# A change to a kernel

A Trainium2 kernel in raw Bass. Each change is traced through the code before it is run; then its result is given, and at the end why.

## The inputs

The reference program's inputs, by name, type and shape:

~~~text
x: float32 [2, 1024, 256]
ctx_1024: float32 [2, 77, 256]
L0_xattn_w_q: float32 [256, 256]
L0_xattn_w_k: float32 [256, 256]
L0_xattn_w_v: float32 [256, 256]
L0_xattn_w_o: float32 [256, 256]
L0_ffn_gate_w: float32 [8, 256]
L0_ffn_w1: float32 [8, 256, 256]
L0_ffn_w2: float32 [8, 256, 256]
L0_ffn_w3: float32 [8, 256, 256]
L0_ffn_sw1: float32 [256, 256]
L0_ffn_sw2: float32 [256, 256]
L0_ffn_sw3: float32 [256, 256]
L0_ffn_expert_bias: float32 [8]
~~~

## The kernel

This version passes the check below. Parts that the changes do not touch are left out, as marked.

~~~python
import numpy as np
import concourse.bass as bass
from concourse import mybir
F32 = mybir.dt.float32
F32R = mybir.dt.float32r
BF16 = mybir.dt.bfloat16
I32 = mybir.dt.int32
U32 = mybir.dt.uint32
ALU = mybir.AluOpType
ACT = mybir.ActivationFunctionType
AXX = mybir.AxisListType.X
P = 128
BATCH, SEQ, DIM = 2, 1024, 256
KEYS, HEADS = 77, 16
HD = DIM // HEADS
TOKENS = BATCH * SEQ
TILES = TOKENS // P
TILES_PER_BATCH = SEQ // P
KT = DIM // P
EXPERTS, TOPK = 8, 2
# ... lines 21 to 23 left out
BANK_COLS = HEADS_PER_BANK * KEYS
HALF_COLS = HEADS * KEYS // 2
CHUNKS = -(-HEADS * KEYS // P)
WHOLE_CHUNKS, CHUNK_REST = divmod(HEADS * KEYS, P)
PCOLS = CHUNKS * P
VHEADS = 3
# ... lines 30 to 38 stand in the diff
EXPERT, SCORE, ID_EVEN, ID_ODD = DIM, DIM + 2, DIM + 4, DIM + 5
ROW = DIM + 6
ROW_BUFS = 8
LIST_BUFS = 4
RESULTS = TOPK * TOKENS
TILES_B = TOPK * TOKENS // P + EXPERTS - 1
PART = 512
PARTS = (EXPERTS + 1) * EW // PART
PART_ORDER = tuple(range(EXPERTS * EW // PART, PARTS)) + tuple(range(EXPERTS * EW // PART))
# ... lines 48 to 57 stand in the diff
def group_ending(t):
    for g, (first, n) in enumerate(GROUPS):
# ... lines 60 to 74 stand in the diff
    return t.rearrange("p (a b) -> p a b", a=a)
def layer_kernel(nc, x, xt, ctxt, wqt, wkt, wvt, wot, gatet, bias, wffn, out):
    def sb(name, n, dt=F32):
        return nc.alloc_sbuf_tensor(name, [P, n], dt)
    lists = nc.dram_tensor("lists", [EXPERTS * REGION + P, ROW], F32, kind="Internal").ap()
    results = nc.dram_tensor("results", [RESULTS + 2 * P, DIM], F32, kind="Internal").ap()
    resid = sb("resid", TILES * DIM)
    value_rows = nc.dram_tensor("value_rows", [BATCH, HEADS * KEYS, HD], F32, kind="Internal").ap()
    x_t = x2_t = sb("x_t", TILES * DIM)
    rows = sb("rows", ROW_BUFS * ROW)
# ... lines 85 to 95 left out
    wq, attn, attn_t = attn_both[:, :], attn_both[:, 0:DIM], attn_both[:, DIM:2 * DIM]
# ... lines 97 to 104 left out
    ident = sb("ident", P)
# ... lines 106 to 113 left out
    iota_j = sb("iota_j", TILES_B)
    ones_e = sb("ones_e", EXPERTS)
    pad_rows = sb("pad_rows", ROW)
    ids = sb("ids", TILES)
    stats1, mv1, rstd1 = sb("stats1", 6), sb("mv1", 2 * TILES), sb("rstd1", TILES)
# ... lines 119 to 124 stand in the diff
    head_row = sb("head_row", HEADS_PER_BANK)
    v_rows0 = sb("v_rows0", CHUNKS * HD)
# ... lines 127 to 129 left out
    onehot, picked, picked_r = (sb(n, 4 * TOPK * EXPERTS) for n in ("onehot", "picked", "picked_r"))
    chosen, ranks2, dest_f = (sb(n, 4 * TOPK) for n in ("chosen", "ranks2", "dest_f"))
# ... lines 132 to 138 left out
    column_i, row_i = sb("column_i", TILES_B, I32), sb("row_i", TILES_B, I32)
    x2_hi, x2_lo = sb("x2_hi", 2 * DIM, F32R), sb("x2_lo", 2 * DIM, F32R)
    act_s, hid = sb("act_s", DIM), sb("hid", 2 * DIM)
    h_hi, h_lo = sb("h_hi", DIM, F32R), sb("h_lo", DIM, F32R)
# ... lines 143 to 150 left out
    sum_tiles = w_hi[:, 0:TILES * TOPK * DIM].bitcast(F32).rearrange("p (t w) -> p t w", t=TILES)
    psum = nc.alloc_psum_tensor("psum", [P, 8 * BANK], F32)
    bank = [psum[:, n * BANK:(n + 1) * BANK] for n in range(8)]
    o_b, q_b, a_b, r_b = bank[4:8]
    hidden_b, ht_b, y_b = (bank[3], bank[0]), bank[1], bank[2]
# ... lines 156 to 169 left out
    w_in, scat = [s[f"w_in{n}"] for n in range(STAGES)], [s[f"scat{n}"] for n in range(ROW_BUFS)]
    b_in, b_out = [s[f"b_in{n}"] for n in range(LIST_BUFS)], [s["b_out0"], s["b_out1"]]
    c_in = [s[f"c_in{n}"] for n in range(len(SUM_GROUPS))]
    links_of = [2 + 2 * n + 6 for _, n in GROUPS]
    links_before = [sum(links_of[:g]) for g in range(len(GROUPS))]
    with nc.Block() as block:
        @block.sync
        def _(sp):
            x_tiles = x.rearrange("(t p) d -> p t d", p=P)
            resid_tiles = resid[:, :].rearrange("p (t d) -> p t d", d=DIM)
# ... lines 180 to 206 left out
            for e in range(EXPERTS):
                n_rows = sp.value_load(counts_i[0:1, e:e + 1], min_val=0, max_val=TOKENS)
                sp.dma_start(lists[bass.ds(n_rows + e * REGION, P), :], pad_rows[:, :]).then_inc(s["pad_out"], 16)
            sp.wait_ge(s["table_step"], TABLE_LINKS)
            sp.wait_ge(s["pad_out"], 16 * (EXPERTS + 1))
            for n in range(ROW_BUFS):
                sp.wait_ge(scat[n], 16 * TOPK * (TILES // ROW_BUFS))
            for j in range(TILES_B):
                row = sp.value_load(row_i[0:1, j:j + 1], min_val=0, max_val=EXPERTS * REGION)
                need(sp, s["b_t_ps"], j - LIST_BUFS + 1)
                need(sp, s["b_meta"], j - LIST_BUFS + 1)
                sp.dma_start(list_rows[:, cols(j % LIST_BUFS, ROW)],
                             lists[bass.ds(row, P), :]).then_inc(b_in[j % LIST_BUFS], 16)
            for par in range(2):
                sp.wait_ge(b_out[par], 16 * ((TILES_B + 1 - par) // 2))
            token_rows = results[0:RESULTS, :].rearrange("(t k) d -> t (k d)", k=TOPK)
# ... lines 223 to 228 stand in the diff
                     (silu_table, 0.0), (ones_e, 1.0), (minus_half, -0.5), (row_max, 0.0), (v_rows0, 0.0), (act_s, 0.0))
            for t, value in fills:
                pool.memset(t[:, :], value).then_inc(s["filled"], 1)
            pool.memset(probs[:, HEADS * KEYS:PCOLS], 0.0).then_inc(s["filled"], 1)
            for t, pitch, n in ((iota_e, 1, EXPERTS), (iota_m, P, TILES), (iota_j, 1, TILES_B)):
# ... lines 234 to 246 left out
            pool.tensor_tensor(head_mask[:, :], head_of[:, 0:HEADS_PER_BANK], head_of[:, HEADS_PER_BANK:],
                               ALU.add).then_inc(s["masked"], 1)
# ... lines 249 to 256 left out
            for a, b, value in ((0, ROW, 0.0), (EXPERT, EXPERT + TOPK, -1.0)):
                need(pool, s["pads_done"], 1 if a else 0)
# ... lines 259 to 261 left out
                          allow_small_or_imprecise_dtypes=True).then_inc(s["pads_done"], 1)
            def query_scale(t):
# ... lines 264 to 279 stand in the diff
                for k in range(TOPK):
                    n = t * TOPK + k
                    pool.indirect_dma_start(
                        lists, bass.IndirectOffsetOnAxis(ap=dest[:, n:n + 1], axis=0),
                        rows[:, cols(slot, ROW)], None).then_inc(scat[slot], 16)
            def low_parts(i):
                for n in parts_at(i):
                    pool.wait_ge(s["split_hi"], n + 1)
                    for piece in range(PART // PIECE):
                        to = bass.ds(PART_ORDER[n] * PART + piece * PIECE, PIECE)
                        of = bass.ds((n % STAGES) * PART + piece * PIECE, PIECE)
                        pool.tensor_tensor(w_lo[:, to], w_stage[:, of], w_hi[:, to].bitcast(F32),
                                           ALU.subtract).then_inc(s["split_lo"], 1)
# ... lines 293 to 310 stand in the diff
                pool.indirect_dma_start(
                    results, bass.IndirectOffsetOnAxis(ap=place[:, j:j + 1], axis=0),
                    y_rows[:, cols(par)], None).then_inc(b_out[par], 16)
        @block.scalar
        def _(act):
# ... lines 316 to 319 left out
            act.dma_start(bias_b[:, :], bias.partition_broadcast(P)).then_inc(s["bias_in"], 16)
            def copied(to, source, ready, value, done):
                act.wait_ge(s[ready], value)
                act.activation(to, source, ACT.Copy).then_inc(s[done], 1)
            act.wait_ge(s["k_ps"], 1)
# ... lines 325 to 331 stand in the diff
                    act.wait_ge(s["rstd1_done"], i + 1)
                act.activation(v3(probs[:, cols(g, HALF_COLS)], 2),
                               v3(psum[:, 2 * g * BANK:2 * (g + 1) * BANK], 2)[:, :, 0:BANK_COLS],
                               ACT.Exp, scale=rstd1[:, i:i + 1]).then_inc(s["exped"], 1)
# ... lines 336 to 343 left out
            def tokens_t(t):
                copied(x2_t[:, cols(t)], r_b[:, 0:DIM], "t2_ps", t + 1, "t2_out")
            def logits(t):
                g = group_ending(t)
                if g is not None:
                    act.wait_ge(s["gate_ps"], t + 1)
# ... lines 350 to 382 stand in the diff
                                   scale=share[:, j:j + 1]).then_inc(s["b_y"], 1)
            copied(q_hi[:, :], q_b[:, 0:DIM], "q_ps", 1, "q_high")
            copied(v_raw, o_b[0:KEYS, 0:BATCH * DIM], "v_ps", 1, "v_out")
# ... lines 386 to 388 left out
            for i in range(TILES):
                high_parts(i)
                peaks(i)
                exponentials(i, 0)
# ... lines 393 to 429 stand in the diff
            def values(b):
                dve.wait_ge(s[f"v_in{b}"], 32)
                to = v3(vals[:, cols(b, VN * HV)], VN)
                source = v3(v_rows[b], CHUNKS)
                for h in range(VHEADS):
                    tt(to[:, h::VHEADS, 0:HD], source, val_mask[:, h::VHEADS].unsqueeze(2)
                       .to_broadcast([P, CHUNKS, HD]), ALU.mult).then_inc(s["v_done"], 1)
                dve.tensor_copy(to[:, :, HD:HV], val_mask[:, :].unsqueeze(2)).then_inc(s["v_done"], 1)
            def keys(b):
                for half in range(2):
                    for raw, part in ((k_raw_hi, k_hi), (k_raw_lo, k_lo)):
                        tt(v3(part[:, cols(b * 2 + half, BANK_COLS)], HEADS_PER_BANK),
# ... lines 442 to 444 left out
                           ALU.mult).then_inc(s["k_masked"], 1)
            def stats_first(t):
# ... lines 447 to 449 left out
                dve.bn_stats(stats1[:, :], resid[:, cols(t)]).then_inc(s["ln1_step"], 1)
# ... lines 451 to 453 left out
            def stats_variance(t):
                dve.wait_ge(s["ln1_step"], 3 * t + 2)
                ts(ve1[:, t:t + 1], mv1[:, 2 * t + 1:2 * t + 2], EPS, None, ALU.add).then_inc(s["ln1_step"], 1)
            def residual(t):
                x1 = resid[:, cols(t)]
                dve.wait_ge(s["o_ps"], t + 1)
                tt(x1, x1, a_b[:, 0:DIM], ALU.add).then_inc(s["x1_done"], 1)
                dve.wait_ge(s["x1_done"], t + 1)
                dve.bn_stats(stats2[:, :], x1).then_inc(s["ln2_step"], 1)
            def residual_mean(t):
                dve.wait_ge(s["ln2_step"], 3 * t + 1)
                dve.bn_aggr(mv2[:, 2 * t:2 * t + 2], stats2[:, :]).then_inc(s["ln2_step"], 1)
            def residual_variance(t):
                dve.wait_ge(s["ln2_step"], 3 * t + 2)
                ts(ve2[:, t:t + 1], mv2[:, 2 * t + 1:2 * t + 2], EPS, None, ALU.add).then_inc(s["ln2_step"], 1)
            def divided(t):
                heads = v3(o_b[:, 0:HEADS * HV], HEADS)
                dve.wait_ge(s["pv_ps"], t + 1)
                dve.reciprocal(row_inv[:, :].unsqueeze(2), heads[:, :, HD:HV]).then_inc(s["inv_done"], 1)
                dve.wait_ge(s["inv_done"], t + 1)
                tt(v3(attn[:, :], HEADS), heads[:, :, 0:HD],
                   row_inv[:, :].unsqueeze(2).to_broadcast([P, HEADS, HD]), ALU.mult).then_inc(s["normed"], 1)
            def query_low(t):
                dve.wait_ge(s["q_high"], t + 1)
                tt(q_lo[:, :], q_b[:, 0:DIM], q_hi[:, :].bitcast(F32), ALU.subtract).then_inc(s["q_low"], 1)
            def route_choice(g):
                n, done, w = GROUPS[g][1], links_before[g], GROUPS[g][1] * EXPERTS
                step = s["route_step"]
                dve.wait_ge(s["tanh_g"], g + 1)
                if g == 0:
                    dve.wait_ge(s["bias_in"], 16)
                ts(score[:, 0:w], th[:, 0:w], 0.5, 0.5, ALU.mult, ALU.add).then_inc(step, 1)
                dve.wait_ge(step, done + 1)
                tt(v3(ranked[:, 0:w], n), v3(score[:, 0:w], n),
                   bias_b[:, :].unsqueeze(1).to_broadcast([P, n, EXPERTS]), ALU.add).then_inc(step, 1)
                dve.wait_ge(step, done + 2)
                for u in range(n):
                    dve.max(top8[:, cols(u, EXPERTS)], ranked[:, cols(u, EXPERTS)]).then_inc(step, 1)
                for u in range(n):
                    dve.wait_ge(step, done + 3 + u)
                    dve.max_index(top8_i[:, cols(u, EXPERTS)], top8[:, cols(u, EXPERTS)],
                                  ranked[:, cols(u, EXPERTS)]).then_inc(step, 1)
            def route_masks(g):
                first, n = GROUPS[g]
                slot, done, w = first % ROW_BUFS, links_before[g] + 2 + 2 * n, n * EXPERTS
# ... lines 499 to 523 left out
            def ranks_picked(g):
                first, n = GROUPS[g]
                w = n * EXPERTS
                hot = onehot[:, 0:2 * w].rearrange("p (t k e) -> p t k e", t=n, k=TOPK)
                to = picked_r[:, 0:2 * w].rearrange("p (t k e) -> p t k e", t=n, k=TOPK)
                dve.wait_ge(s["rank_ps"], g + 1)
                tt(to, hot, v3(a_b[:, RANK_COL:RANK_COL + w], n).unsqueeze(2)
                   .to_broadcast([P, n, TOPK, EXPERTS]), ALU.mult).then_inc(s["rank_read"], 1)
            def placed(g):
                first, n = GROUPS[g]
                slot, w = first % ROW_BUFS, n * EXPERTS
                meta = rows[:, slot * ROW:(slot + n) * ROW].rearrange("p (t c) -> p t c", t=n)
                to = picked_r[:, 0:2 * w].rearrange("p (t k e) -> p t k e", t=n, k=TOPK)
                dve.tensor_copy(meta[:, :, EXPERT:EXPERT + TOPK], v3(chosen[:, 0:n * TOPK], n)).then_inc(s["place_step"], 1)
                dve.wait_ge(s["rank_read"], g + 1)
                dve.tensor_reduce(v3(ranks2[:, 0:n * TOPK], n), to, axis=AXX, op=ALU.add).then_inc(s["place_step"], 1)
                dve.tensor_copy(meta[:, :, ID_EVEN:ID_ODD + 1],
                                ids[:, first:first + n].unsqueeze(2).to_broadcast([P, n, 2])).then_inc(s["place_step"], 1)
                dve.wait_ge(s["place_step"], 4 * g + 3)
                stt(dest_f[:, 0:n * TOPK], chosen[:, 0:n * TOPK], float(REGION), ranks2[:, 0:n * TOPK],
                    ALU.mult, ALU.add).then_inc(s["place_step"], 1)
                dve.wait_ge(s["place_step"], 4 * g + 4)
                dve.tensor_copy(dest[:, first * TOPK:(first + n) * TOPK],
                                dest_f[:, 0:n * TOPK]).then_inc(s["dest_done"], 1)
# ... lines 548 to 551 left out
            ts(v3(of_head[:, :], HEADS_PER_BANK), head_row[:, :].unsqueeze(2)
               .to_broadcast([P, HEADS_PER_BANK, KEYS]), -1.0, None, ALU.mult).then_inc(s["head_rows"], 1)
            dve.wait_ge(s["k_high"], 1)
            stt(k_raw_lo, r_b[:, 0:2 * BATCH * KEYS], float(HD) ** -0.5, k_raw_hi.bitcast(F32),
                ALU.mult, ALU.subtract).then_inc(s["k_low"], 1)
            dve.wait_ge(s["mean_ps"], 1)
            tt(v3(wq_c[:, :], KT), v3(wq[:, :], KT), a_b[:, 0:DIM].unsqueeze(1).to_broadcast([P, KT, DIM]),
               ALU.subtract).then_inc(s["centred"], 1)
# ... lines 560 to 564 left out
            stats_mean(0)
            stats_variance(0)
# ... lines 567 to 583 stand in the diff
                    stats_first(i + 1)
                    query_low(i + 1)
# ... lines 586 to 589 left out
                    values(0)
# ... lines 591 to 608 stand in the diff
                par = n % 2
# ... lines 610 to 626 stand in the diff
                dve.wait_ge(b_in[buf], 16 * (j // LIST_BUFS + 1))
                a = buf * ROW
                ts(is_mine[:, :], list_rows[:, a + EXPERT:a + EXPERT + TOPK], expert_f[:, j:j + 1], None,
                   ALU.is_equal).then_inc(s["b_mine"], 1)
            def my_share(j):
                a = (j % LIST_BUFS) * ROW
                dve.wait_ge(s["b_mine"], j + 1)
                tt(shares[:, :], is_mine[:, :], list_rows[:, a + SCORE:a + SCORE + TOPK],
                   ALU.mult).then_inc(s["b_share"], 1)
                a += (ID_EVEN, ID_ODD)[j % 2]
                tt(place[:, j:j + 1], list_rows[:, a:a + 1], is_mine[:, 1:2], ALU.add).then_inc(s["b_share"], 1)
                dve.wait_ge(s["b_share"], 2 * (j + 1))
                tt(share[:, j:j + 1], shares[:, 0:1], shares[:, 1:2], ALU.add).then_inc(s["b_meta"], 1)
# ... lines 640 to 690 stand in the diff
            dve.tensor_tensor_scan(end_tile[:, :], ones_e[:, :], n_tiles[:, :], 0.0,
                                   ALU.mult, ALU.add).then_inc(table, 1)
# ... lines 693 to 706 stand in the diff
            ts(before_f[:, :], expert_f[:, :], float(REGION), None, ALU.mult).then_inc(table, 1)
            dve.wait_ge(table, 10)
            stt(row_f[:, :], row_f[:, :], float(P), before_f[:, :], ALU.mult, ALU.add).then_inc(table, 1)
# ... lines 710 to 725 stand in the diff
            def product(to, stationary, moving, start=True, stop=True, group=True):
# ... lines 727 to 730 left out
            def transposed(to, source):
                for kt in range(KT):
                    last = pe.transpose(to[:, cols(kt, P)], source[:, cols(kt, P)], ident[:, :])
                return last
            def values():
                pe.wait_ge(s["wv_in"], 16)
                for b in range(BATCH):
                    for kt in range(KT):
                        last = mm(o_b[0:KEYS, cols(b)], ctx_t[:, cols(kt * BATCH + b, KEYS)], wv[:, cols(kt)],
                                  start=kt == 0, stop=kt == KT - 1)
                last.then_inc(s["v_ps"], 1)
            def queries(t):
# ... lines 743 to 746 left out
                for half in range(2):
                    for kt in range(KT):
                        last = mm(q_b[:, cols(half, P)], wq_c[:, kt * DIM + half * P:kt * DIM + (half + 1) * P],
                                  x_t[:, t * DIM + kt * P:t * DIM + (kt + 1) * P], start=kt == 0, stop=kt == KT - 1)
                last.then_inc(s["q_ps"], 1)
            def scores(t):
# ... lines 753 to 757 left out
                for half in range(2):
                    for r in range(2):
# ... lines 760 to 762 left out
                        last = product(bank[2 * r + half][:, 0:BANK_COLS], q, k, group=False)
# ... lines 764 to 770 stand in the diff
                    pe.wait_ge(s["head_rows"], 2)
                for g in range(4):
                    tile = slice(32 * g, 32 * (g + 1))
                    last = mm(bank[g][:, 0:BANK_COLS], peak_t[tile, :], of_head[tile, :], start=False, stop=True,
                              skip_group_check=True)
                last.then_inc(s["shifted"], 1)
            def probs_transposed(t, lo, hi):
                for c in range(lo, hi):
                    last = pe.transpose(bank[c // 4][:, cols(c % 4, P)], probs[:, cols(c, P)], ident[:, :])
                    if c % 4 == 3 or c == CHUNKS - 1:
                        last.then_inc(s["pt_ps"], 1)
            def attended(t, lo=0, hi=CHUNKS):
# ... lines 783 to 785 left out
                for c in range(lo, hi):
                    if c % 4 == 0:
                        pe.wait_ge(s["pt_out"], 3 * t + c // 4 + 1)
                    last = mm(o_b[:, head_base(c) * HV:(head_base(c) + VHEADS) * HV],
# ... lines 790 to 793 left out
            def attn_transposed(t):
                pe.wait_ge(s["normed"], t + 1)
                need(pe, s["x1_done"], t)
                transposed(a_b, attn).then_inc(s["at_ps"], 1)
            def projected(t):
                if t == 0:
                    pe.wait_ge(s["wo_in"], 16)
                pe.wait_ge(s["at_out"], t + 1)
                for kt in range(KT):
                    last = mm(a_b[:, 0:DIM], attn_t[:, cols(kt, P)], wo[:, cols(kt)],
                              start=kt == 0, stop=kt == KT - 1)
                last.then_inc(s["o_ps"], 1)
            def normed_transposed(t):
                pe.wait_ge(s["xn2_done"], t + 1)
                g = group_of(t)
                if GROUPS[g][0] == t:
                    need(pe, s["tanh_g"], g)
                slot = t % ROW_BUFS
                transposed(r_b, rows[:, slot * ROW:slot * ROW + DIM]).then_inc(s["t2_ps"], 1)
            def gates(t):
                if t == 0:
                    pe.wait_ge(s["gate_in"], 16)
                pe.wait_ge(s["t2_out"], t + 1)
                a = LOGIT_COL + (t - GROUPS[group_of(t)][0]) * EXPERTS
                for kt in range(KT):
                    last = mm(r_b[:, a:a + EXPERTS], x2_t[:, t * DIM + kt * P:t * DIM + (kt + 1) * P],
                              gate[:, cols(kt, EXPERTS)], start=kt == 0, stop=kt == KT - 1)
# ... lines 821 to 827 stand in the diff
                   start=True, stop=False)
                if g:
                    mm(v3(a_b[:, RANK_COL:RANK_COL + w], n), ones[:, :],
                       mask_sum[:, cols(g, EXPERTS)].unsqueeze(1).to_broadcast([P, n, EXPERTS]),
                       start=False, stop=False)
                for u in range(n - 1):
                    left = n - 1 - u
                    last = mm(v3(a_b[:, RANK_COL + (u + 1) * EXPERTS:RANK_COL + w], left), ones[:, :],
                              mask[:, cols(first + u, EXPERTS)].unsqueeze(1).to_broadcast([P, left, EXPERTS]),
                              start=False, stop=u == n - 2)
                last.then_inc(s["rank_ps"], 1)
            def counted():
                mm(r_b[:, COUNT_COL:COUNT_COL + EXPERTS], ones[:, :],
                   mask_sum[:, cols(len(GROUPS), EXPERTS)]).then_inc(s["counts_ps"], 1)
            pe.wait_ge(s["ctx_in"], 16)
            pe.wait_ge(s["wk_in"], 16)
            for half in range(2):
                for kt in range(KT):
                    last = mm(r_b[:, cols(half, BATCH * KEYS)],
# ... lines 847 to 851 left out
            for kt in range(KT):
                last = mm(a_b[:, 0:DIM], mean_of[:, :], wq[:, cols(kt)], start=kt == 0, stop=kt == KT - 1)
            last.then_inc(s["mean_ps"], 1)
# ... lines 855 to 857 left out
            for i in range(TILES):
                scores(i)
                if live(i - 1):
                    attended(i - 1, 0, VALUE_SPLIT)
# ... lines 862 to 864 left out
                peaks(i)
# ... lines 866 to 878 stand in the diff
                    attn_transposed(i - 1)
# ... lines 880 to 896 stand in the diff
                for kt in range(KT):
                    last = product(hidden_b[par], [v[:, cols(par * KT + kt, P)] for v in (x2_hi, x2_lo)],
                                   [v[:, bass.ds(column + kt * UP, UP)] for v in (w_hi, w_lo)],
# ... lines 900 to 945 stand in the diff
    n = w_t.shape[-1]
    return np.ascontiguousarray(w_t.reshape(KT, P, n).transpose(1, 0, 2).reshape(P, KT * n))
def kernel(**inputs):
# ... lines 949 to 954 left out
    def expert(w1, w3, w2):
# ... lines 956 to 958 left out
    shared = expert(a["ffn_sw1"], a["ffn_sw3"], a["ffn_sw2"])
# ... lines 960 to 978 left out
~~~

## The check

Each version is built for the chip and then run in the instruction-level simulator with its race detector on. The run must end, and the outputs must be finite and agree with the reference within bounds. A version can fail by a data race, a semaphore race, a deadlock, NaN or inf, wrong values, a read of memory that it has not written, or a refusal by the build. The simulator fills memory that was never written with NaN and refuses most reads of bytes that still belong to an earlier tile. The race detector takes semaphore waits and drains, with what follows from them, as order. Queue order serves between TensorE's matmuls and transposes, except in the row-tile case below; on another engine it does not order a compute instruction's write after an earlier compute instruction's read, whatever the distance. It also counts as data races, when nothing orders them, two engines on one PSUM bank and 32-partition quadrant, reads included; two matmuls from different row tiles of one tiling mode into one bank and quadrant; and two Pool instructions in which different Q7 cores both read or both write the same 16 partitions, the cores being counted from each operand's start partition. A wait on an engine's compute instruction covers its earlier compute instructions. Most reads of SBUF or PSUM bytes last written under another tensor's name are refused, padding included.

## Change 1, to the kernel above

~~~diff
--- before.py
+++ after.py
@@ -30,9 +30,9 @@
 VN = CHUNKS * VHEADS
 VW = VHEADS * HD
 HV = HD + 1
-VALUE_SPLIT = 7
-SPLIT_FROM = 2
-SCATTER_LAG = 9
+VALUE_SPLIT = 8
+SPLIT_FROM, SPLIT_PARTS = 2, 3
+SCATTERS = {9: (0,), 10: (1,), 11: (2, 3), 13: (4, 5), 14: (6, 7, 8), 15: (9,)}
 UP = 2 * DIM
 EW = KT * UP + KT * DIM
 REGION = TOKENS + P
@@ -48,10 +48,13 @@
 SHARED_PARTS = EW // PART
 STAGES = 4
 PIECE = 256
-GROUPS = ((0, 4), (4, 4), (8, 3), (11, 3), (14, 2))
-SUM_GROUPS = [(t, 2) for t in range(0, 14, 2)] + [(14, 1), (15, 1)]
+GROUPS = ((0, 4), (4, 4), (8, 2), (10, 2), (12, 2), (14, 2))
+EARLY = 9
+ITEMS = TILES + TILES_B
+LAST_EXPERT = EARLY + TILES_B - 1
+SUM_GROUPS = ((0, 2), (2, 2), (4, 2), (6, 2), (8, 1), (9, 2), (11, 2), (13, 2), (15, 1))
 LOGIT_COL, COUNT_COL = DIM, DIM + 32
-RANK_COL = DIM
+RANK_COL, PEAK_COL = DIM, DIM + P
 TABLE_LINKS = 13
 def head_base(c):
     return min(P * c // KEYS, HEADS - VHEADS)
@@ -60,15 +63,26 @@
         if first + n - 1 == t:
             return g
     return None
+def placed_in(i):
+    for g, (first, n) in enumerate(GROUPS):
+        if first + n - 1 + (5 if n == 4 else 4) == i:
+            return g
+    return None
 def group_of(t):
     return max(g for g, (first, _) in enumerate(GROUPS) if first <= t)
+def shared_tile(n):
+    if n < EARLY:
+        return n
+    return n - TILES_B if n > LAST_EXPERT else None
+def shared_before(n):
+    return min(n, EARLY) + max(n - LAST_EXPERT - 1, 0)
 def need(eng, semaphore, value):
     if value > 0:
         eng.wait_ge(semaphore, value)
 def live(t):
     return 0 <= t < TILES
 def parts_at(i):
-    return [n for n in range(PARTS) if n // 2 + SPLIT_FROM == i]
+    return [n for n in range(PARTS) if n // SPLIT_PARTS + SPLIT_FROM == i]
 def cols(n, width=DIM):
     return bass.ds(n * width, width)
 def v3(t, a):
@@ -119,6 +133,7 @@
     ve1, ve2 = sb("ve1", TILES), sb("ve2", TILES)
     minus_half = sb("minus_half", 1)
     stats2, mv2, rstd2 = sb("stats2", 6), sb("mv2", 2 * TILES), sb("rstd2", TILES)
+    shift2 = sb("shift2", TILES)
     q_hi, q_lo = sb("q_hi", DIM, F32R), sb("q_lo", DIM, F32R)
     row_max, row_inv = sb("row_max", P), sb("row_inv", HEADS)
     peak_t, of_head = sb("peak_t", P, F32R), sb("of_head", BANK_COLS, F32R)
@@ -223,6 +238,11 @@
             token_tiles = token_rows.rearrange("(t p) w -> p t w", p=P)
             for n, (t, tiles) in enumerate(SUM_GROUPS):
                 sp.dma_start(sum_tiles[:, t:t + tiles, :], token_tiles[:, t:t + tiles, :]).then_inc(c_in[n], 16)
+            out_tiles = out.rearrange("(t p) d -> p t d", p=P)
+            for n, (t, tiles) in enumerate(SUM_GROUPS):
+                sp.wait_ge(s["c_sum"], n + 1)
+                sp.dma_start(out_tiles[:, t:t + tiles, :], resid_tiles[:, t:t + tiles, :]).then_inc(s["c_out"], 16)
+            sp.wait_ge(s["c_out"], 16 * len(SUM_GROUPS))
         @block.gpsimd
         def _(pool):
             fills = ((ident, 0.0), (head_of, 1.0), (mean_of, 1.0 / DIM), (val_mask, 1.0), (upper, 1.0), (ones, 1.0),
@@ -264,16 +284,13 @@
                 pool.wait_ge(s["ln1_step"], 3 * (t + 1))
                 pool.tensor_tensor(rstd1[:, t:t + 1], ve1[:, t:t + 1], minus_half[:, :],
                                    ALU.pow).then_inc(s["rstd1_done"], 1)
-            def normed_rows(t):
-                slot = t % ROW_BUFS
+            def norm_scale(t):
                 pool.wait_ge(s["ln2_step"], 3 * (t + 1))
                 pool.tensor_tensor(rstd2[:, t:t + 1], ve2[:, t:t + 1], minus_half[:, :],
                                    ALU.pow).then_inc(s["rstd2_done"], 1)
-                pool.wait_ge(s["rstd2_done"], t + 1)
-                need(pool, scat[slot], 16 * TOPK * (t // ROW_BUFS))
-                pool.tensor_scalar(rows[:, slot * ROW:slot * ROW + DIM], resid[:, cols(t)],
-                                   mv2[:, 2 * t:2 * t + 1], rstd2[:, t:t + 1],
-                                   ALU.subtract, ALU.mult).then_inc(s["xn2_done"], 1)
+                pool.wait_ge(s["rstd2_done"], 2 * t + 1)
+                pool.tensor_tensor(shift2[:, t:t + 1], mv2[:, 2 * t:2 * t + 1], rstd2[:, t:t + 1],
+                                   ALU.mult).then_inc(s["rstd2_done"], 1)
             def scatter(t):
                 slot = t % ROW_BUFS
                 pool.wait_ge(s["dest_done"], group_of(t) + 1)
@@ -293,18 +310,20 @@
             query_scale(0)
             for i in range(TILES):
                 if live(i - 2):
-                    normed_rows(i - 2)
-                if i >= SCATTER_LAG:
-                    scatter(i - SCATTER_LAG)
-                low_parts(i)
+                    norm_scale(i - 2)
                 if live(i + 1):
                     query_scale(i + 1)
-            scatter(TILES - SCATTER_LAG)
-            normed_rows(TILES - 2)
-            scatter(TILES - SCATTER_LAG + 1)
-            normed_rows(TILES - 1)
-            for t in range(TILES - SCATTER_LAG + 2, TILES):
-                scatter(t)
+                for t in SCATTERS.get(i, ()):
+                    scatter(t)
+                low_parts(i)
+            norm_scale(TILES - 2)
+            scatter(10)
+            scatter(11)
+            scatter(12)
+            norm_scale(TILES - 1)
+            scatter(13)
+            scatter(14)
+            scatter(15)
             for j in range(TILES_B):
                 par = j % 2
                 pool.wait_ge(s["b_y"], j + 1)
@@ -325,7 +344,7 @@
             act.activation(k_raw_hi, r_b[:, 0:2 * BATCH * KEYS], ACT.Copy,
                            scale=float(HD) ** -0.5).then_inc(s["k_high"], 1)
             def peaks(i):
-                copied(peak_t[:, :], q_b[:, DIM:DIM + P], "peak_ps", i + 1, "peak_out")
+                copied(peak_t[:, :], a_b[:, PEAK_COL:PEAK_COL + P], "peak_ps", i + 1, "peak_out")
             def exponentials(i, g):
                 if g == 0:
                     act.wait_ge(s["shifted"], i + 1)
@@ -350,33 +369,39 @@
                     n = GROUPS[g][1] * EXPERTS
                     act.activation(th[:, 0:n], r_b[:, LOGIT_COL:LOGIT_COL + n], ACT.Tanh,
                                    scale=0.5).then_inc(s["tanh_g"], 1)
+            def normed_rows(t):
+                slot = t % ROW_BUFS
+                act.wait_ge(s["rstd2_done"], 2 * t + 2)
+                need(act, scat[slot], 16 * TOPK * (t // ROW_BUFS))
+                act.activation(rows[:, slot * ROW:slot * ROW + DIM], resid[:, cols(t)], ACT.Identity,
+                               scale=rstd2[:, t:t + 1], bias=shift2[:, t:t + 1]).then_inc(s["xn2_done"], 1)
             def x_high(n):
-                par = n % 2
-                if n < TILES:
+                par, t = n % 2, shared_tile(n)
+                if t is not None:
                     need(act, s["b_h_ps"], n - 1)
-                    source = x2_t[:, cols(n)]
+                    source = x2_t[:, cols(t)]
                 else:
-                    act.wait_ge(s["b_t_ps"], n - TILES + 1)
+                    act.wait_ge(s["b_t_ps"], n - EARLY + 1)
                     source = q_b[:, 0:DIM]
                 act.activation(x2_hi[:, cols(par)], source, ACT.Copy).then_inc(s["b_x_high"], 1)
             def silu(n):
                 act.wait_ge(s["b_h_ps"], n + 1)
                 need(act, s["b_hid"], n)
                 gates = hidden_b[n % 2][:, 0:DIM]
-                if n < TILES:
+                if shared_tile(n) is not None:
                     act.activation(act_s[:, :], gates, ACT.Silu).then_inc(s["b_silu"], 1)
                 else:
-                    j = n - TILES
+                    j = n - EARLY
                     act.wait_ge(s["b_meta"], j + 1)
                     act.activation(act_s[:, :], gates, ACT.Silu, scale=share[:, j:j + 1]).then_inc(s["b_silu"], 1)
             def step_b(n):
                 copied(h_hi[:, :], ht_b[:, 0:DIM], "b_ht_ps", n + 1, "b_h_high")
-                if n + 3 < TILES + TILES_B:
+                if n + 3 < ITEMS:
                     x_high(n + 3)
-                if n + 2 < TILES + TILES_B:
+                if n + 2 < ITEMS:
                     silu(n + 2)
-                if n >= TILES:
-                    j = n - TILES
+                if shared_tile(n) is None:
+                    j = n - EARLY
                     act.wait_ge(s["b_y_ps"], n + 1)
                     need(act, b_out[j % 2], (j - j % 2) * 8)
                     act.activation(y_rows[:, cols(j % 2)], y_b[:, 0:DIM], ACT.Copy,
@@ -393,37 +418,36 @@
                 exponentials(i, 1)
                 if live(i + 1):
                     copied(q_hi[:, :], q_b[:, 0:DIM], "q_ps", i + 2, "q_high")
+                if i == TILES - 1:
+                    x_high(0)
+                    x_high(1)
                 if live(i - 2):
-                    tokens_t(i - 2)
+                    normed_rows(i - 2)
                 probs_out(i, 0)
                 if live(i - 1):
                     copied(attn_t[:, :], a_b[:, 0:DIM], "at_ps", i, "at_out")
                 probs_out(i, 1)
                 probs_out(i, 2)
                 if live(i - 2):
+                    tokens_t(i - 2)
                     logits(i - 2)
-                if i == TILES - 1:
-                    x_high(0)
-                    x_high(1)
             silu(0)
+            normed_rows(TILES - 2)
             x_high(2)
             silu(1)
+            copied(attn_t[:, :], a_b[:, 0:DIM], "at_ps", TILES, "at_out")
             tokens_t(TILES - 2)
-            copied(attn_t[:, :], a_b[:, 0:DIM], "at_ps", TILES, "at_out")
-            step_b(0)
-            logits(TILES - 2)
-            step_b(1)
-            step_b(2)
+            copied(h_hi[:, :], ht_b[:, 0:DIM], "b_ht_ps", 1, "b_h_high")
+            x_high(3)
+            silu(2)
+            normed_rows(TILES - 1)
+            copied(h_hi[:, :], ht_b[:, 0:DIM], "b_ht_ps", 2, "b_h_high")
             tokens_t(TILES - 1)
-            step_b(3)
+            x_high(4)
             logits(TILES - 1)
-            for n in range(4, TILES + TILES_B):
+            silu(3)
+            for n in range(2, ITEMS):
                 step_b(n)
-            out_tiles, resid_tiles = out.rearrange("(t p) d -> p t d", p=P), v3(resid[:, :], TILES)
-            for n, (t, tiles) in enumerate(SUM_GROUPS):
-                act.wait_ge(s["c_sum"], n + 1)
-                act.dma_start(out_tiles[:, t:t + tiles, :], resid_tiles[:, t:t + tiles, :]).then_inc(s["c_out"], 16)
-            act.wait_ge(s["c_out"], 16 * len(SUM_GROUPS))
         @block.vector
         def _(dve):
             tt, stt, ts = dve.tensor_tensor, dve.scalar_tensor_tensor, dve.tensor_scalar
@@ -567,17 +591,16 @@
             for i in range(TILES):
                 if live(i - 2):
                     residual(i - 2)
+                    residual_mean(i - 2)
+                    residual_variance(i - 2)
                 dve.wait_ge(s["s_ps"], i + 1)
                 if i == 0:
                     dve.wait_ge(s["filled"], 17)
                 dve.tensor_reduce(v3(row_max[:, :], 4)[:, :, 0:HEADS_PER_BANK], score_view,
                                   axis=AXX, op=ALU.max).then_inc(s["maxed"], 1)
-                if live(i - 2):
-                    residual_mean(i - 2)
-                    residual_variance(i - 2)
-                g = group_ending(i - 5)
-                if g is not None:
-                    ranks_picked(g)
+                placing = placed_in(i)
+                if placing is not None:
+                    ranks_picked(placing)
                 if live(i - 1):
                     divided(i - 1)
                 if live(i + 1):
@@ -591,18 +614,21 @@
                 if i == 1:
                     keys(1)
                     values(1)
-                if g is not None:
-                    placed(g)
+                if placing is not None:
+                    placed(placing)
                 g = group_ending(i - 4)
-                if g is not None:
+                if g is not None and GROUPS[g][1] == 4:
                     route_masks(g)
                 g = group_ending(i - 3)
                 if g is not None:
                     route_choice(g)
+                    if GROUPS[g][1] == 2:
+                        route_masks(g)
             def x_low(n):
                 par = n % 2
                 dve.wait_ge(s["b_x_high"], n + 1)
-                source = x2_t[:, cols(n)] if n < TILES else q_b[:, 0:DIM]
+                t = shared_tile(n)
+                source = q_b[:, 0:DIM] if t is None else x2_t[:, cols(t)]
                 tt(x2_lo[:, cols(par)], source, x2_hi[:, cols(par)].bitcast(F32),
                    ALU.subtract).then_inc(s["b_x_low"], 1)
             def hidden(n):
@@ -610,17 +636,17 @@
                 dve.wait_ge(s["b_silu"], n + 1)
                 need(dve, s["b_ht_ps"], n - 1)
                 to, up = hid[:, cols(par)], hidden_b[par][:, DIM:2 * DIM]
-                if n < TILES:
+                if shared_tile(n) is not None:
                     tt(to, act_s[:, :], up, ALU.mult).then_inc(s["b_hid"], 1)
                 else:
-                    j = n - TILES
+                    j = n - EARLY
                     stt(to, up, share[:, j:j + 1], act_s[:, :], ALU.mult, ALU.mult).then_inc(s["b_hid"], 1)
             def h_low(n):
                 dve.wait_ge(s["b_h_high"], n + 1)
                 tt(h_lo[:, :], ht_b[:, 0:DIM], h_hi[:, :].bitcast(F32), ALU.subtract).then_inc(s["b_h_low"], 1)
             def shared_added(n):
                 dve.wait_ge(s["b_y_ps"], n + 1)
-                acc = resid[:, cols(n)]
+                acc = resid[:, cols(shared_tile(n))]
                 tt(acc, acc, y_b[:, 0:DIM], ALU.add).then_inc(s["b_added"], 1)
             def mine(j):
                 buf = j % LIST_BUFS
@@ -640,51 +666,55 @@
             def step_b(n):
                 h_low(n)
                 m = n + 3
-                if m >= TILES and m < TILES + TILES_B:
-                    mine(m - TILES)
-                if m < TILES + TILES_B:
+                expert = m < ITEMS and shared_tile(m) is None
+                if expert:
+                    mine(m - EARLY)
+                if m < ITEMS:
                     x_low(m)
-                if m >= TILES and m < TILES + TILES_B:
-                    my_share(m - TILES)
-                if n + 2 < TILES + TILES_B:
+                if expert:
+                    my_share(m - EARLY)
+                if n + 2 < ITEMS:
                     hidden(n + 2)
-                if n < TILES:
+                if shared_tile(n) is not None:
                     shared_added(n)
+            before_last, last = len(GROUPS) - 2, len(GROUPS) - 1
             x_low(0)
             x_low(1)
             residual(TILES - 2)
             residual_mean(TILES - 2)
             residual_variance(TILES - 2)
+            route_choice(before_last)
             hidden(0)
+            route_masks(before_last)
+            ranks_picked(before_last)
+            divided(TILES - 1)
             x_low(2)
-            divided(TILES - 1)
+            placed(before_last)
             hidden(1)
-            step_b(0)
-            route_choice(3)
-            route_masks(3)
+            h_low(0)
             residual(TILES - 1)
             residual_mean(TILES - 1)
             residual_variance(TILES - 1)
-            step_b(1)
+            x_low(3)
+            hidden(2)
+            shared_added(0)
+            h_low(1)
+            x_low(4)
+            shared_added(1)
+            hidden(3)
+            route_choice(last)
+            route_masks(last)
             step_b(2)
-            ranks_picked(3)
-            placed(3)
-            step_b(3)
-            step_b(4)
-            route_choice(4)
-            route_masks(4)
-            step_b(5)
-            step_b(6)
             table = s["table_step"]
             dve.wait_ge(s["counts_ps"], 1)
             dve.tensor_copy(counts_i[:, :], r_b[:, COUNT_COL:COUNT_COL + EXPERTS]).then_inc(s["counted"], 1)
             dve.tensor_copy(counts[:, :], r_b[:, COUNT_COL:COUNT_COL + EXPERTS]).then_inc(table, 1)
-            ranks_picked(4)
-            placed(4)
+            ranks_picked(last)
+            placed(last)
             dve.wait_ge(table, 1)
             tt(v3(over[:, :], EXPERTS), counts[:, :].unsqueeze(2).to_broadcast([P, EXPERTS, TILES]),
                iota_m[:, :].unsqueeze(1).to_broadcast([P, EXPERTS, TILES]), ALU.is_gt).then_inc(table, 1)
-            step_b(7)
+            step_b(3)
             dve.wait_ge(table, 2)
             dve.tensor_reduce(n_tiles[:, :], v3(over[:, :], EXPERTS), axis=AXX, op=ALU.add).then_inc(table, 1)
             dve.wait_ge(table, 3)
@@ -693,14 +723,13 @@
             dve.wait_ge(table, 4)
             tt(v3(passed, TILES_B), iota_j[:, :].unsqueeze(2).to_broadcast([P, TILES_B, EXPERTS]),
                end_tile[:, :].unsqueeze(1).to_broadcast([P, TILES_B, EXPERTS]), ALU.is_ge).then_inc(table, 1)
-            step_b(8)
+            step_b(4)
             dve.wait_ge(table, 5)
             dve.tensor_reduce(expert_f[:, :], v3(passed, TILES_B), axis=AXX, op=ALU.add).then_inc(table, 1)
             tt(v3(passed_n, TILES_B), v3(passed, TILES_B),
                n_tiles[:, :].unsqueeze(1).to_broadcast([P, TILES_B, EXPERTS]), ALU.mult).then_inc(table, 1)
             dve.wait_ge(table, 7)
             dve.tensor_reduce(before_f[:, :], v3(passed_n, TILES_B), axis=AXX, op=ALU.add).then_inc(table, 1)
-            step_b(9)
             dve.wait_ge(table, 8)
             tt(row_f[:, :], iota_j[:, :], before_f[:, :], ALU.subtract).then_inc(table, 1)
             dve.wait_ge(table, 9)
@@ -710,16 +739,20 @@
             dve.wait_ge(table, 11)
             ts(row_i[:, :], row_f[:, :], float(EXPERTS * REGION), None, ALU.min).then_inc(table, 1)
             ts(column_i[:, :], expert_f[:, :], float(EXPERTS - 1), float(EW), ALU.min, ALU.mult).then_inc(table, 1)
-            for n in range(10, TILES + TILES_B):
+            def summed(g):
+                t, tiles = SUM_GROUPS[g]
+                acc, rows_b = v3(resid[:, :], TILES)[:, t:t + tiles, :], sum_tiles[:, t:t + tiles, :]
+                dve.wait_ge(c_in[g], 16)
+                dve.wait_ge(s["b_added"], t + tiles)
+                tt(acc, acc, rows_b[:, :, 0:DIM], ALU.add).then_inc(s["c_first"], 1)
+                dve.wait_ge(s["c_first"], g + 1)
+                tt(acc, acc, rows_b[:, :, DIM:], ALU.add).then_inc(s["c_sum"], 1)
+            for n in range(5, ITEMS):
                 step_b(n)
-            for n, (t, tiles) in enumerate(SUM_GROUPS):
-                acc, rows_b = v3(resid[:, :], TILES)[:, t:t + tiles, :], sum_tiles[:, t:t + tiles, :]
-                dve.wait_ge(c_in[n], 16)
-                if n == 0:
-                    dve.wait_ge(s["b_added"], TILES)
-                tt(acc, acc, rows_b[:, :, 0:DIM], ALU.add).then_inc(s["c_first"], 1)
-                dve.wait_ge(s["c_first"], n + 1)
-                tt(acc, acc, rows_b[:, :, DIM:], ALU.add).then_inc(s["c_sum"], 1)
+                if n >= ITEMS - 4:
+                    summed(n - (ITEMS - 4))
+            for g in range(4, len(SUM_GROUPS)):
+                summed(g)
         @block.tensor
         def _(pe):
             mm = pe.matmul
@@ -764,7 +797,7 @@
                 last.then_inc(s["s_ps"], 1)
             def peaks(t):
                 pe.wait_ge(s["maxed"], t + 1)
-                pe.transpose(q_b[:, DIM:DIM + P], row_max[:, :], ident[:, :]).then_inc(s["peak_ps"], 1)
+                pe.transpose(a_b[:, PEAK_COL:PEAK_COL + P], row_max[:, :], ident[:, :]).then_inc(s["peak_ps"], 1)
             def shifted(t):
                 pe.wait_ge(s["peak_out"], t + 1)
                 if t == 0:
@@ -821,7 +854,8 @@
                 last.then_inc(s["gate_ps"], 1)
             def ranks(g):
                 first, n = GROUPS[g]
-                pe.wait_ge(s["x1_done"], min(first + n + 3, TILES))
+                pe.wait_ge(s["x1_done"], min(first + n + (3 if n == 4 else 2), TILES))
+                need(pe, s["peak_out"], min(first + n + (5 if n == 4 else 4), TILES))
                 w = n * EXPERTS
                 pe.wait_ge(s["route_step"], links_before[g] + links_of[g])
                 mm(a_b[:, RANK_COL:RANK_COL + w], upper[:, :], mask[:, first * EXPERTS:first * EXPERTS + w],
@@ -866,13 +900,11 @@
                 if live(i - 1):
                     attended(i - 1, VALUE_SPLIT, CHUNKS)
                 shifted(i)
-                g = group_ending(i - 5)
+                g = placed_in(i)
                 if g is not None:
                     ranks(g)
                 if live(i + 1):
                     queries(i + 1)
-                if live(i - 2):
-                    normed_transposed(i - 2)
                 pe.wait_ge(s["exped"], 2 * i + 1)
                 probs_transposed(i, 0, 4)
                 if live(i - 1):
@@ -880,17 +912,20 @@
                 pe.wait_ge(s["exped"], 2 * i + 2)
                 probs_transposed(i, 4, CHUNKS)
                 if live(i - 2):
-                    gates(i - 2)
+                    normed_transposed(i - 2)
                 if live(i - 1):
                     projected(i - 1)
+                if live(i - 2):
+                    gates(i - 2)
             def rows_transposed(j):
-                pe.wait_ge(s["b_x_low"], TILES + j)
+                pe.wait_ge(s["b_x_low"], EARLY + j)
                 pe.wait_ge(b_in[j % LIST_BUFS], 16 * (j // LIST_BUFS + 1))
                 transposed(q_b, list_rows[:, cols(j % LIST_BUFS, ROW)]).then_inc(s["b_t_ps"], 1)
             def first_column(n):
-                if n < TILES:
+                if shared_tile(n) is not None:
                     return EXPERTS * EW
-                return pe.value_load(column_i[0:1, n - TILES:n - TILES + 1], min_val=0, max_val=(EXPERTS - 1) * EW)
+                j = n - EARLY
+                return pe.value_load(column_i[0:1, j:j + 1], min_val=0, max_val=(EXPERTS - 1) * EW)
             def gate_up(n, column):
                 par = n % 2
                 pe.wait_ge(s["b_x_low"], n + 1)
@@ -900,46 +935,53 @@
                                    start=kt == 0, stop=kt == KT - 1)
                 last.then_inc(s["b_h_ps"], 1)
             ahead = [EXPERTS * EW]
-            def step_b(n):
+            def hidden_transposed(n):
                 pe.wait_ge(s["b_hid"], n + 1)
                 transposed(ht_b, hid[:, cols(n % 2)]).then_inc(s["b_ht_ps"], 1)
-                if n + 3 >= TILES and n + 3 < TILES + TILES_B:
-                    if n + 3 == TILES:
-                        pe.wait_ge(s["split_lo"], PARTS * (PART // PIECE))
-                        pe.wait_ge(s["table_step"], TABLE_LINKS)
-                    rows_transposed(n + 3 - TILES)
-                if n + 2 < TILES + TILES_B:
-                    gate_up(n + 2, ahead[0])
-                column = first_column(n)
-                if n + 3 < TILES + TILES_B:
-                    ahead[0] = first_column(n + 3)
+            def down(n, column):
                 pe.wait_ge(s["b_h_low"], n + 1)
                 for kt in range(KT):
                     last = product(y_b[:, 0:DIM], [v[:, cols(kt, P)] for v in (h_hi, h_lo)],
                                    [v[:, bass.ds(column + KT * UP + kt * DIM, DIM)] for v in (w_hi, w_lo)],
                                    start=kt == 0, stop=kt == KT - 1)
                 last.then_inc(s["b_y_ps"], 1)
+            def step_b(n):
+                hidden_transposed(n)
+                if n + 3 < ITEMS and shared_tile(n + 3) is None:
+                    if n + 3 == EARLY:
+                        pe.wait_ge(s["split_lo"], PARTS * (PART // PIECE))
+                        pe.wait_ge(s["table_step"], TABLE_LINKS)
+                    rows_transposed(n + 3 - EARLY)
+                if n + 2 < ITEMS:
+                    gate_up(n + 2, ahead[0])
+                column = first_column(n)
+                if n + 3 < ITEMS:
+                    ahead[0] = first_column(n + 3)
+                down(n, column)
+            shared = EXPERTS * EW
             pe.wait_ge(s["split_lo"], SHARED_PARTS * (PART // PIECE))
-            gate_up(0, EXPERTS * EW)
+            gate_up(0, shared)
             attended(TILES - 1)
-            gate_up(1, EXPERTS * EW)
+            ranks(len(GROUPS) - 2)
+            gate_up(1, shared)
+            attn_transposed(TILES - 1)
             normed_transposed(TILES - 2)
-            attn_transposed(TILES - 1)
-            step_b(0)
+            hidden_transposed(0)
+            projected(TILES - 1)
             gates(TILES - 2)
-            projected(TILES - 1)
-            step_b(1)
-            ranks(3)
-            step_b(2)
+            gate_up(2, shared)
+            down(0, shared)
+            hidden_transposed(1)
             normed_transposed(TILES - 1)
-            step_b(3)
+            down(1, shared)
             gates(TILES - 1)
-            step_b(4)
-            step_b(5)
-            step_b(6)
-            ranks(4)
+            gate_up(3, shared)
+            hidden_transposed(2)
+            gate_up(4, shared)
+            ranks(len(GROUPS) - 1)
             counted()
-            for n in range(7, TILES + TILES_B):
+            down(2, shared)
+            for n in range(3, ITEMS):
                 step_b(n)
 _OUT = ((BATCH, SEQ, DIM), "float32")
 def _partition_first(w_t):
~~~

### Trace

1. The hunks, in order.
- Constants: `VALUE_SPLIT` 7 to 8. `SPLIT_PARTS` 3 is new, and `SCATTERS` replaces the lag.
- `GROUPS` becomes six groups. `EARLY`, `ITEMS`, `LAST_EXPERT`, new `SUM_GROUPS` and `PEAK_COL` (a_b columns 384 to 511) appear.
- Helpers: `placed_in`, `shared_tile`, `parts_at` with three parts per trip. `shift2` is a new SBUF tensor.
- SP: takes over the output stores (`c_sum`, `c_out`).
- Pool: `normed_rows` becomes `norm_scale`, with two `rstd2_done` increments per tile. Scatters are rescheduled.
- ACT: `normed_rows` runs as an Identity activation into `rows`. `peaks` reads a_b, and items map through `shared_tile`.
- DVE: placing moves, the tail is reordered, and `summed` mixes with the last steps.
- PE: `peaks` goes to a_b, `ranks` gets new waits, `normed_transposed` moves later, and the tail is split into finer calls.

2. Sizes. EW = 2·512 + 2·256 = 1536, so PARTS = 9·1536/512 = 27. Three per trip from i=2 ends at i=10. Part n0+2 of trip i reuses the stage of part n0-2, whose low half belongs to Pool trip i-1. Pool at i=9 does, before its low parts, `scatter(0)`, which needs `dest_done` 1 from DVE trip 8. That trip shows no need of a later ACT trip, so the ring advances as far as the printed lines show; the stage loads are left out.

3. Does placing follow routing inside the loop? Group 0 (ends 3): choice at 6, masks at 7, placed at 8. Group 1 (ends 7): 10, 11, 12. Group 2 (8,2): choice and masks at 12, placed at 13. Group 3 (10,2): 14, then 15. Groups 4 and 5 give 17 and 19 from `placed_in`, so they fall to the tail. `route_step` totals follow group order, as `links_before` expects.

4. Scatters and row slots. `normed_rows(8)` on ACT trip 10 needs `scat[0]` at 32, from `scatter(0)` on Pool trip 9. `normed_rows(12)` on trip 14 needs `scatter(4)`, on Pool trip 13, whose group was placed on DVE trip 12. Tiles 14 and 15 need scatters 6 and 7, on trip 14. These waits can be met.

5. Can `peaks(i)` in a_b meet another engine there? The transpose waits `maxed` i+1, and DVE issues `residual(i-2)`, the a_b reader, before that reduce; a wait on DVE covers it. ACT's copy signals `peak_out` i+1, and `shifted(i)` waits for it before `ranks`. `attn_transposed(i-1)` waits `normed`, which DVE signals after `ranks_picked`. The Trainium skill's PSUM page asks for ordering by bank and quadrant; these waits supply it.

6. The value of `shift2`. The old row was (resid - mean)·rstd, by `ALU.subtract, ALU.mult`. The new code writes `shift2` = `mv2`·`rstd2`, and ACT computes scale·in + bias, as the Trainium skill's ScalarE page states. That is resid·rstd + mean·rstd. Is a minus hidden anywhere? `mv2` comes straight from `bn_aggr` and was formerly subtracted, so it holds the mean; `rstd2` is a power and positive. The sign is wrong, by 2·mean·rstd per element. It would show as wrong values if the run ended; host lines left out cannot be seen to cancel it.

7. `ranks` in loop trips: `pe.wait_ge(s["x1_done"], min(first + n + (3 if n == 4 else 2), TILES))`. Group 0 waits 7 at i=8, where `residual(6)` gives 7. Group 2 waits 12 at i=13, where `residual(11)` gives 12. Group 3 waits 14 at i=15, where `residual(13)` gives 14. The value is i-1 each time, available on that DVE trip.

8. `ranks(len(GROUPS) - 2)` in the tail is group 4, (12, 2). The wait is min(12+2+2, 16) = 16. `residual` does one `.then_inc(s["x1_done"], 1)` per tile and then waits `t + 1`, so 16 needs `residual(15)`. That begins with `dve.wait_ge(s["o_ps"], t + 1)`, which is `o_ps` 16. `o_ps` rises once per `projected(t)`, so the sixteenth comes from `projected(TILES - 1)`.

9. Where does PE issue that call? The tail reads `gate_up(0, shared)`, `attended(TILES - 1)`, `ranks(len(GROUPS) - 2)`, `gate_up(1, shared)`, `attn_transposed(TILES - 1)`, `normed_transposed(TILES - 2)`, `hidden_transposed(0)`, `projected(TILES - 1)`. `projected(15)` stands behind the `ranks` wait in PE's own stream. A wait in that stream cannot be passed by a later matmul; the Trainium skill's TensorE page has only LDWEIGHTS pulled ahead, with matmuls in program order.

10. Could another increment reach 16? On DVE, loop trips run `residual(0)` to `residual(13)` and the tail adds `residual(TILES - 2)`, for 15. `attn_transposed(t)` needs `x1_done` at t, which agrees with one per tile. DVE also meets `ranks_picked(before_last)`, which waits `rank_ps` 5, before `divided(TILES - 1)` and `residual(TILES - 1)`. So DVE waits on PE's ranks while PE waits on DVE's residual.

11. Was the old form safe? Its `ranks(3)` for (11, 3) waited min(17, 16) = 16 too, but PE called it after `projected(TILES - 1)` and `step_b(1)`, and DVE had `residual(TILES - 1)` ahead of `ranks_picked(3)`. The reordering takes away that condition.

12. Remaining places. `sum_tiles` covers w_hi columns 0 to 8191, while late shared items read from 12288 upward. `summed(0)` at n=51 waits `c_in[0]`, which follows expert items ending at 47, and `b_added` 2. `x_high(48)` waits `b_h_ps` 47, so `gate_up(46)` has read its half of `x2_hi`. None of these shows a fault.

13. Weighing. The cycle in steps 8 to 10 occurs on every schedule and stops PE and DVE before any final output. The sign in step 6 would give wrong values, but the comparison is not reached. No race shows before the tail. The forecast is a deadlock, with PE waiting for `x1_done` 16 in `ranks` of group 4.

Verdict before the run: it deadlocks (chance of passing: 2 in 100).

### Result

The version deadlocked.

~~~text
DeadlockException: Deadlock detected!
simulate(): machine quiescent with 17 timeline(s) still parked — deadlock:
  core 0 I-1217: parked on SemWait { wait: SyncWait { sync_type: semaphore, id: 168, ant_name: Some("dest_done"), wait_mode: sem_ge_imm, wait_value: Some(5), wait_reg: None }, receive_overhead_ns: 8 }
  core 0 I-122: parked on SemWait { wait: SyncWait { sync_type: semaphore, id: 178, ant_name: Some("counted"), wait_mode: sem_ge_imm, wait_value: Some(1), wait_reg: None }, receive_overhead_ns: 0 }
  core 0 I-1806: parked on SemWait { wait: SyncWait { sync_type: semaphore, id: 188, ant_name: Some("b_h_ps"), wait_mode: sem_ge_imm, wait_value: Some(2), wait_reg: None }, receive_overhead_ns: 4 }
  core 0 I-2876: parked on SemWait { wait: SyncWait { sync_type: semaphore, id: 165, ant_name: Some("rank_ps"), wait_mode: sem_ge_imm, wait_value: Some(5), wait_reg: None }, receive_overhead_ns: 7 }
[cut]
~~~

## Trying a fix

Steps 8 to 10 hold: the printed waits for `dest_done` 5, `counted` 1 and `b_h_ps` 2 all follow group 4's stuck `ranks`; the message is cut before `x1_done`. That call needs count 15, the last group 16. Step 6's sign needs mending too: minus mean times `rstd2`.

~~~diff
--- before.py
+++ after.py
@@ -290,6 +290,6 @@
                                    ALU.pow).then_inc(s["rstd2_done"], 1)
                 pool.wait_ge(s["rstd2_done"], 2 * t + 1)
-                pool.tensor_tensor(shift2[:, t:t + 1], mv2[:, 2 * t:2 * t + 1], rstd2[:, t:t + 1],
-                                   ALU.mult).then_inc(s["rstd2_done"], 1)
+                pool.tensor_scalar(shift2[:, t:t + 1], mv2[:, 2 * t:2 * t + 1], rstd2[:, t:t + 1], -1.0,
+                                   ALU.mult, ALU.mult).then_inc(s["rstd2_done"], 1)
             def scatter(t):
                 slot = t % ROW_BUFS
@@ -855,5 +855,5 @@
             def ranks(g):
                 first, n = GROUPS[g]
-                pe.wait_ge(s["x1_done"], min(first + n + (3 if n == 4 else 2), TILES))
+                pe.wait_ge(s["x1_done"], min(first + n + (3 if n == 4 else 2), TILES - (g < len(GROUPS) - 1)))
                 need(pe, s["peak_out"], min(first + n + (5 if n == 4 else 4), TILES))
                 w = n * EXPERTS
~~~

Group 4 now waits for `residual(14)`, the last reader of `a_b` before it, so PE reaches `projected(15)`; loop groups keep 7, 11, 12 and 14, and the last keeps 16. The row becomes (resid - mean)·rstd again. Risks are the pointer scalar beside an immediate on Pool, a race in the reordered tail, and waits in left-out lines such as those of `route_masks`. The printed tail waits form no further cycle, so a pass is likelier than not. Chance of passing: 73 in 100.

The patched version passed the check.

The run confirms that group 4's wait for 15 frees PE and that both edits together pass; the patched version was not run on a chip. The patch cures the deadlock and gives up none of the change. The wait edit had no run alone, so how far the wrong `shift2` moved the outputs is not shown.

## Why change 1 failed

A wait in an engine's stream holds back the later instructions of that stream, so it may not ask for an increment that one of them has to bring about; the rule comes from the code's streams. Before the change, PE called `ranks(3)` after `projected(TILES - 1)`, and DVE ran `residual(TILES - 1)` before `ranks_picked(3)`.

For the second fault: scale·in + bias equals (in - mean)·scale only with the bias -mean·scale.

A chip would hang too (not run), since no instruction that can still issue raises `x1_done` to 16.

The trace in hindsight. The forecast was right. Steps 8 to 10 decided it, and they hold. The deadlock fits step 10's count, in which no other increment could reach 16. Step 2 left the stage loads open and step 6 the host lines. Step 6's fault stood in the failing code and ran in the loop from `norm_scale(0)` on, but the run stopped before the outputs were compared, so its wrong values were not seen. The patched version mends the wait and the sign together, and its outputs agreed with the reference.

To carry over. When calls in a kernel tail are reordered, recheck every wait that they cross, recompute a clamped one such as `min(..., TILES)` for every group, and check that the increment it names does not depend on an instruction later in the waiting engine's own stream. Check the algebra of a rewritten formula as well, since a deadlock hides wrong values.
